# A change to a kernel

A Trainium2 kernel in Tile for eight cores. Each change is traced through the code before it is run; then its result is given, and at the end why.

## The inputs

From the reference program:

~~~python
kernel_name = 'mk_prb_d1_jaxref_r4_1b7da6'
~~~

The reference program's inputs, by name, type and shape, before any split over the cores:

~~~text
L0_attn_hidden_states: bfloat16 [1, 2048, 1024]
L0_attn_in_proj_w: bfloat16 [10304, 1024]
L0_attn_conv_weight: bfloat16 [6144, 4]
L0_attn_conv_bias: bfloat16 [6144]
L0_attn_dt_bias: bfloat16 [64]
L0_attn_A_log: bfloat16 [64]
L0_attn_D: bfloat16 [64]
L0_attn_norm_weight: bfloat16 [4096]
L0_attn_out_proj_w: bfloat16 [1024, 4096]
L0_ffn_W_base: bfloat16 [1024, 1024]
L0_ffn_b_base: bfloat16 [1024]
L0_ffn_W_router: bfloat16 [8, 1024]
L0_ffn_A: bfloat16 [8, 16, 1024]
L0_ffn_B: bfloat16 [8, 1024, 16]
~~~

## The kernel

This version passes the check below. Lines that stand in the diff are not repeated here, as marked.

~~~python
import concourse.bass as bass
import concourse.tile as tile
from concourse import mybir
from concourse.masks import make_identity
BF = mybir.dt.bfloat16
F32 = mybir.dt.float32
ALU = mybir.AluOpType
ACT = mybir.ActivationFunctionType
ALL = ("core_a", "core_b", "hbm")
RG = [list(range(8))]
L = 2048
DM = 1024
W = 512
NW = L // W
T = W // 8
Q = 128
NQ = W // Q
# ... lines 18 to 32 stand in the diff
    nc = tc.nc
    V, S, P, PE, SP = nc.vector, nc.scalar, nc.gpsimd, nc.tensor, nc.sync
    hs = ins["L0_attn_hidden_states"]
    in_w = ins["L0_attn_in_proj_w"]
    cw, cb = ins["L0_attn_conv_weight"], ins["L0_attn_conv_bias"]
    out = outs[0]
# ... lines 39 to 50 stand in the diff
        ident = const.tile([128, 128], BF, name="ident")
        make_identity(nc, ident[:])
        identf = const.tile([128, 128], F32, name="identf")
        make_identity(nc, identf[:])
        tri = const.tile([128, 128], F32, name="tri")
# ... lines 56 to 73 stand in the diff
            inc = cc.remote_dma_broadcast_einops(out, in_, remote_sem=sem, **pattern)
            cc.wait_inc(sem, inc, acquire=[out])
        sstack = ExitStack()
        st = sstack.enter_context(tc.sbuf_pool(name="st", bufs=1))
        xr = []
        for q in range(2):
            t = st.tile([128, DM], BF, name=f"xr{q}")
            for j in range(2):
# ... lines 82 to 89 stand in the diff
            SP.dma_start(out=t[:], in_=in_w[bass.ds(base, 128), :])
            raw[c] = t
        row_base = {c: pid * 512 + (4096 + c * 128) for c in range(4)}
        row_base[4] = pid * 128 + 8192
# ... lines 94 to 107 stand in the diff
        SP.dma_start(out=cwb[:, 0:4, :], in_=cw[bass.ds(pid * 512, 512), :].rearrange("(a p) k -> p a k", p=128))
        SP.dma_start(out=cwb[:, 4, :], in_=cw[bass.ds(pid * 128 + 4096, 128), :])
        SP.dma_start(out=cwb[:, 5, :], in_=cw[bass.ds(pid * 128 + 5120, 128), :])
# ... lines 111 to 146 stand in the diff
            for j in range(2):
                V.bn_stats(stats[:, j, :], xr[q][:, 512 * j:512 * j + 512])
# ... lines 149 to 162 stand in the diff
        def gather_xn(w):
            exchange(xn[w][:], mine[w // 2][:, w % 2], repeat="R p k f -> S p R k f")
        gather_xn(0)
        gather_xn(1)
        win = {}
        flip = [0]
        def evac(dst, src):
            flip[0] += 1
            if flip[0] % 3:
                V.tensor_copy(out=dst, in_=src)
            else:
                S.activation(dst, src, ACT.Copy)
        def transpose_rows(src_of, n, name):
            tp = bank(name, "acc", BF, [128, KT, 128], bufs=2)
# ... lines 177 to 231 stand in the diff
            V.tensor_scalar(out=nm[:], in0=m8[:, 0:1], scalar1=-1.0, scalar2=None, op0=ALU.mult)
            ex = st.tile([128, 9], F32, name="ex", bufs=2)
            S.activation(ex[:, 0:8], lg[:], ACT.Exp, bias=nm[:])
            S.activation(ex[:, 8:9], m8[:, 1:2], ACT.Exp, bias=nm[:])
            den = st.tile([128, 1], F32, name="den", bufs=2)
            V.tensor_scalar(out=den[:], in0=ex[:, 8:9], scalar1=1.0, scalar2=0.5, op0=ALU.add, op1=ALU.mult)
            V.reciprocal(den[:], den[:])
            wt = st.tile([128, 8], F32, name="wt", bufs=2)
            V.scalar_tensor_tensor(out=wt[:], in0=lg[:], scalar=m8[:, 1:2], in1=ex[:, 0:8], op0=ALU.is_ge, op1=ALU.mult)
            V.tensor_scalar(out=wt[:], in0=wt[:], scalar1=den[:], scalar2=None, op0=ALU.mult)
            hw = st.tile([128, 8, 16], BF, name="hw", bufs=2)
            V.tensor_tensor(out=hw[:], in0=hp[:, 0:128].rearrange("p (e r) -> p e r", e=8),
# ... lines 244 to 298 stand in the diff
            S.activation(pr[:, 3, :], acc[:], ACT.Identity, scale=cwf[:, c, 3:4])
            P.tensor_copy(out=carry[:, c, :], in_=h[:, W:W + 3])
            for k in range(3):
                V.tensor_scalar(out=pr[:, k, :], in0=h[:, k:k + W], scalar1=cwf[:, c, k:k + 1], scalar2=None,
                                op0=ALU.mult)
            V.tensor_tensor(out=pr[:, 0:2, :], in0=pr[:, 0:2, :], in1=pr[:, 2:4, :], op=ALU.add)
            V.tensor_tensor(out=conv_out[w][:, c, :], in0=pr[:, 0, :], in1=pr[:, 1, :], op=ALU.add)
# ... lines 306 to 364 stand in the diff
            tp = bank("tps", "tr", BF, [128, 5, 128])
            for c in range(5):
# ... lines 367 to 402 stand in the diff
                    h = 2 * p4 + hh
                    PE.matmul(yp[64 * hh:64 * hh + 64, p4, :], xdt[:, h, :], M[:, h, :], start=True, stop=first)
                if not first:
                    for hh in range(2):
                        h = 2 * p4 + hh
                        PE.matmul(yp[64 * hh:64 * hh + 64, p4, :], state["bf"][:, h, :], ce[:, h, :],
                                  start=False, stop=True)
            if not last:
                sp = bank("sp", "S", F32, [128, 8, 64])
                PE.matmul(sp[:].rearrange("p a b -> p (a b)"), bt[:], xw[:].rearrange("p a b -> p (a b)"),
                          start=True, stop=True)
                if first:
                    sn = state["f"] = wb2.tile([128, 8, 64], F32, name="sn", bufs=1)
                    V.tensor_copy(out=sn[:], in_=sp[:])
                else:
                    sn = state["f"]
                    P.tensor_tensor(out=sn[:], in0=sn[:], in1=eb[:, :, Q - 1:Q].to_broadcast([128, 8, 64]), op=ALU.mult)
                    V.tensor_tensor(out=sn[:], in0=sn[:], in1=sp[:], op=ALU.add)
# ... lines 421 to 502 stand in the diff
~~~

## The check

Each version is built for the chip and then run in the instruction-level simulator with its race detector on. The run must end, and the outputs must be finite and agree with the reference within bounds. A version can fail by a data race, a semaphore race, a deadlock, NaN or inf, wrong values, a read of memory that it has not written, or a refusal by the build. The simulator fills memory that was never written with NaN and refuses most reads of bytes that still belong to an earlier tile. Tile gives a tile its slot at its first write; tiles of one tag take their slots in the order in which the code first writes them, while other ready work may be reordered; a deadlock over slots is found when the kernel is built. The race detector takes semaphore waits and drains, with what follows from them, as order. Queue order serves between TensorE's matmuls and transposes, except in the row-tile case below; on another engine it does not order a compute instruction's write after an earlier compute instruction's read, whatever the distance. It also counts as data races, when nothing orders them, two engines on one PSUM bank and 32-partition quadrant, reads included; two matmuls from different row tiles of one tiling mode into one bank and quadrant; and two Pool instructions in which different Q7 cores both read or both write the same 16 partitions, the cores being counted from each operand's start partition. A wait on an engine's compute instruction covers its earlier compute instructions. Most reads of SBUF or PSUM bytes last written under another tensor's name are refused, padding included.

## Change 1, to the kernel above

~~~diff
--- before.py
+++ after.py
@@ -18,15 +18,17 @@
 KT = DM // 128
 NT = 6
 EPS = 1e-5
-NSEM = 4 + 1 + 4 + 4 + 4
+PIECES = [(0, 0, 4), (1, 0, 4), (2, 0, 4), (3, 0, 2), (3, 2, 1), (3, 3, 1)]
+NSEM = NW + 2 + 2 * len(PIECES)
+EXPS, SILU = "natural_log_exp_and_others", "silu_and_others"
 def input_shard_spec():
     return {
-        "L0_attn_dt_bias": (ALL,),
         "L0_attn_A_log": (ALL,),
         "L0_attn_D": (ALL,),
         "L0_attn_norm_weight": (ALL,),
         "L0_attn_out_proj_w": (None, ALL),
-        "L0_ffn_W_base": (None, ALL),
+        "L0_ffn_W_base": (ALL, None),
+        "L0_ffn_b_base": (ALL,),
         "L0_ffn_B": (None, ALL, None),
     }
 def kernel(tc, ins, outs):
@@ -39,12 +41,16 @@
     pid = SP.partition_id()
     from contextlib import ExitStack
     with ExitStack() as es:
-        es.enter_context(nc.allow_low_precision("bf16 intermediates")) if hasattr(nc, "allow_low_precision") else None
         const = es.enter_context(tc.sbuf_pool(name="const", bufs=1))
         keep = es.enter_context(tc.sbuf_pool(name="keep", bufs=1))
         xn = [keep.tile([128, 8, KT, T], BF, name=f"xn{w}") for w in range(NW)]
-        wo = keep.tile([128, 8, 4, DM], BF, name="wo")
-        recv = [keep.tile([128, 8, 4, T], BF, name=f"recv{w}") for w in range(NW)]
+        recv = [keep.tile([128, 8, NQ, 128], BF, name=f"recv{w}") for w in range(2)]
+        g0 = keep.tile([128, 8, KT, T], BF, name="g0")
+        hwt_all = keep.tile([128, 8, NW, T], BF, name="hwt_all")
+        rdt = keep.tile([128, 8, 2, 8], F32, name="rdt")
+        wo = keep.tile([128, 4, DM], BF, name="wo")
+        wbt = keep.tile([128, KT + 1, 128], BF, name="wbt")
+        resb = keep.tile([128, NW * NQ, 128], BF, name="resb")
         ps = es.enter_context(tc.psum_pool(name="ps", bufs=1))
         def bank(name, tag, dtype=F32, shape=None, bufs=1):
             return ps.tile(shape or [128, 512], dtype, name=name, tag=tag, bufs=bufs)
@@ -56,18 +62,14 @@
         P.memset(tri[:], 1.0)
         P.affine_select(out=tri[:], in_=tri[:], compare_op=ALU.is_ge, fill=0.0, base=0,
                         pattern=[[1, 128]], channel_multiplier=-1)
-        ones = const.tile([128, 128], BF, name="ones")
-        P.memset(ones[:], 1.0 / 512.0)
-        epst = const.tile([128, 1], F32, name="epst")
-        V.memset(epst[:], EPS)
+        one = const.tile([128, 1], BF, name="one")
+        P.memset(one[:], 1.0)
         onet = const.tile([128, 1], F32, name="onet")
         V.memset(onet[:], 1.0)
-        wstack = ExitStack()
-        wbp = wstack.enter_context(tc.sbuf_pool(name="wbp", bufs=1, side="right"))
-        wb = wbp.tile([128, 8, DM + 128], BF, name="wb")
+        wa = es.enter_context(tc.sbuf_pool(name="wa", bufs=2))
         cc = es.enter_context(tc.collective(
             replica_groups=RG, sems=NSEM,
-            shared_outs=[t[:] for t in (*xn, *recv, wo, wb)]))
+            shared_outs=[t[:] for t in (*xn, *recv, g0, hwt_all, rdt)]))
         free_sems = list(cc.sems)
         def exchange(out, in_, **pattern):
             sem = free_sems.pop(0)
@@ -82,8 +84,15 @@
                 SP.dma_start(out=t[64 * j:64 * j + 64, :],
                              in_=hs[0, bass.ds(pid * T + (2 * q + j) * W, T), :])
             xr.append(t)
-        wdt_raw = st.tile([8, DM], BF, name="wdt_raw")
-        SP.dma_start(out=wdt_raw[:], in_=in_w[bass.ds(pid * 8 + 10240, 8), :])
+        dtr_raw = st.tile([72, DM], BF, name="dtr_raw")
+        S.dma_start(out=dtr_raw[0:64, :], in_=in_w[10240:10304, :])
+        S.dma_start(out=dtr_raw[64:72, :], in_=ins["L0_ffn_W_router"][:, :])
+        a_raw = st.tile([128, DM], BF, name="a_raw")
+        S.dma_start(out=a_raw[:], in_=ins["L0_ffn_A"][:, :, :].rearrange("e r d -> (e r) d"))
+        dtb = const.tile([128, 64], BF, name="dtb")
+        S.dma_start(out=dtb[:], in_=ins["L0_attn_dt_bias"][:].partition_broadcast(128))
+        alog = const.tile([128, 8], BF, name="alog")
+        S.dma_start(out=alog[:], in_=ins["L0_attn_A_log"][:].partition_broadcast(128))
         raw = {}
         def load_rows(c, base):
             t = st.tile([128, DM], BF, name=f"raw{c}", tag="raw", bufs=5)
@@ -94,14 +103,7 @@
         row_base[5] = pid * 128 + 9216
         for c in range(4):
             row_base[6 + c] = pid * 512 + c * 128
-        order = [4, 5, 0, 1, 2, 3, 6, 7, 8, 9]
-        for c in order[:2]:
-            load_rows(c, row_base[c])
-        dtb = const.tile([128, 8], BF, name="dtb")
-        SP.dma_start(out=dtb[:], in_=ins["L0_attn_dt_bias"][:].partition_broadcast(128))
-        alog = const.tile([128, 8], BF, name="alog")
-        SP.dma_start(out=alog[:], in_=ins["L0_attn_A_log"][:].partition_broadcast(128))
-        for c in order[2:6]:
+        for c in (4, 5, 0, 1, 2, 3):
             load_rows(c, row_base[c])
         cwb = const.tile([128, NT, 4], BF, name="cwb")
         cbb = const.tile([128, NT], BF, name="cbb")
@@ -111,36 +113,23 @@
         SP.dma_start(out=cbb[:, 0:4], in_=cb[bass.ds(pid * 512, 512)].rearrange("(a p) -> p a", p=128))
         SP.dma_start(out=cbb[:, 4:5], in_=cb[bass.ds(pid * 128 + 4096, 128)].rearrange("(a p) -> p a", p=128))
         SP.dma_start(out=cbb[:, 5:6], in_=cb[bass.ds(pid * 128 + 5120, 128)].rearrange("(a p) -> p a", p=128))
-        for c in order[6:]:
+        for c in (6, 7, 8, 9):
             load_rows(c, row_base[c])
-        wb_raw = st.tile([128, KT, 128], BF, name="wb_raw")
-        SP.dma_start(out=wb_raw[:], in_=ins["L0_ffn_W_base"][:, :].rearrange("(a p) i -> p a i", p=128))
+        wb_raw = st.tile([128, DM], BF, name="wb_raw")
+        SP.dma_start(out=wb_raw[:], in_=ins["L0_ffn_W_base"][:, :])
         bm_raw = st.tile([128, 8, 16], BF, name="bm_raw")
         SP.dma_start(out=bm_raw[:], in_=ins["L0_ffn_B"][:, :, :].rearrange("e o r -> o e r"))
-        a_raw = st.tile([128, DM], BF, name="a_raw")
-        SP.dma_start(out=a_raw[:], in_=ins["L0_ffn_A"][:, :, :].rearrange("e r d -> (e r) d"))
-        r_raw = st.tile([8, DM], BF, name="r_raw")
-        SP.dma_start(out=r_raw[:], in_=ins["L0_ffn_W_router"][:, :])
-        wo_raw = []
-        for i in range(4):
-            t = st.tile([128, KT, 128], BF, name=f"wo_raw{i}", tag="raw", bufs=5)
-            SP.dma_start(out=t[:], in_=ins["L0_attn_out_proj_w"][:, 128 * i:128 * i + 128].rearrange("(a p) i -> p a i", p=128))
-            wo_raw.append(t)
+        wo_raw = st.tile([128, KT, 512], BF, name="wo_raw")
+        SP.dma_start(out=wo_raw[:], in_=ins["L0_attn_out_proj_w"][:, :].rearrange("(a p) i -> p a i", p=128))
         nwb = const.tile([128, 4], BF, name="nwb")
         SP.dma_start(out=nwb[:], in_=ins["L0_attn_norm_weight"][:].rearrange("(a p) -> p a", p=128))
         dsb = const.tile([128, 4], BF, name="dsb")
         for h in range(2):
             SP.dma_start(out=dsb[64 * h:64 * h + 64, :],
                          in_=ins["L0_attn_D"][:].rearrange("(j two) -> two j", two=2)[h, :].partition_broadcast(64))
-        bias = wbp.tile([128, 512], BF, name="bias")
-        for h in range(2):
-            SP.dma_start(out=bias[64 * h:64 * h + 64, :],
-                         in_=ins["L0_ffn_b_base"][512 * h:512 * h + 512].partition_broadcast(64))
-        xres = wbp.tile([128, NW, 512], BF, name="xres")
-        for w in range(NW):
-            for h in range(2):
-                SP.dma_start(out=xres[64 * h:64 * h + 64, w, :],
-                             in_=hs[0, bass.ds(pid * T + w * W, T), 512 * h:512 * h + 512])
+        bias = st.tile([128, 128], BF, name="bias")
+        SP.dma_start(out=bias[:], in_=ins["L0_ffn_b_base"][:].partition_broadcast(128))
+        SP.dma_start(out=resb[:], in_=hs[0, :, bass.ds(pid * 128, 128)].rearrange("(a p) c -> p a c", p=128))
         mine = []
         for q in range(2):
             stats = st.tile([128, 2, 6], F32, name="stats", bufs=2)
@@ -149,14 +138,13 @@
             mv = st.tile([128, 2], F32, name="mv", bufs=2)
             V.bn_aggr(mv[:], stats[:].rearrange("p a b -> p (a b)"))
             rs = st.tile([128, 1], F32, name="rs", bufs=2)
-            S.activation(rs[:], mv[:, 1:2], ACT.Ln, bias=epst[:])
-            S.activation(rs[:], rs[:], ACT.Exp, scale=-0.5)
+            P.tensor_scalar(out=rs[:], in0=mv[:, 1:2], scalar1=EPS, scalar2=-0.5, op0=ALU.add, op1=ALU.pow)
             xq = xr[q]
             V.tensor_scalar(out=xq[:], in0=xr[q][:], scalar1=mv[:, 0:1], scalar2=rs[:], op0=ALU.subtract, op1=ALU.mult)
             tp = bank("tpx", "tr", BF, [128, KT, 2, T])
             for k in range(KT):
                 PE.transpose(tp[:, k, :, :].rearrange("p a b -> p (a b)"), xq[:, 128 * k:128 * k + 128], ident[:])
-            m = wbp.tile([128, 2, KT, T], BF, name=f"mine{q}")
+            m = st.tile([128, 2, KT, T], BF, name=f"mine{q}")
             V.tensor_copy(out=m[:, 0], in_=tp[:, :, 0, :])
             S.activation(m[:, 1], tp[:, :, 1, :], ACT.Copy)
             mine.append(m)
@@ -177,55 +165,46 @@
             for k in range(KT):
                 PE.transpose(tp[:, k, :n], src_of(k), ident[:n, :n])
             return tp
-        wdt = keep.tile([128, KT, 8], BF, name="wdt")
-        tp = transpose_rows(lambda k: wdt_raw[:, 128 * k:128 * k + 128], 8, "tpd")
-        V.tensor_copy(out=wdt[:], in_=tp[:, :, 0:8])
-        for c in order:
+        def make_win(c):
             tp = transpose_rows(lambda k: raw[c][:, 128 * k:128 * k + 128], 128, "tpw")
             win[c] = keep.tile([128, KT, 128], BF, name=f"win{c}")
             evac(win[c][:], tp[:])
-        wbs = st.tile([128, DM + 128], BF, name="wbs")
-        tp = transpose_rows(lambda k: wb_raw[:, k, :], 128, "tpb")
-        evac(wbs[:, 0:DM], tp[:].rearrange("p k a -> p (k a)"))
-        tp = bank("tpm", "acc", BF, [128, KT, 128], bufs=2)
-        PE.transpose(tp[:, 0, :], bm_raw[:].rearrange("p e r -> p (e r)"), ident[:])
-        evac(wbs[:, DM:DM + 128], tp[:, 0, :])
-        exchange(wb[:], wbs[:], repeat="R p f -> S p R f")
-        gather_xn(2)
-        gather_xn(3)
-        nw = const.tile([128, 4], F32, name="nw")
-        V.tensor_copy(out=nw[:], in_=nwb[:])
-        wos = st.tile([128, 4, DM], BF, name="wos")
-        for i in range(4):
-            tp = transpose_rows(lambda k: wo_raw[i][:, k, :], 128, "tpo")
-            V.tensor_scalar(out=wos[:, i, :], in0=tp[:].rearrange("p k a -> p (k a)"), scalar1=nw[:, i:i + 1],
-                            scalar2=None, op0=ALU.mult)
-            exchange(wo[:, :, i, :], wos[:, i, :], repeat="R p f -> S p R f")
+        art = st.tile([128, KT, 200], BF, name="art")
+        tp = transpose_rows(lambda k: dtr_raw[:, 128 * k:128 * k + 128], 72, "tpd")
+        V.tensor_copy(out=art[:, :, 128:200], in_=tp[:, :, 0:72])
+        tp = transpose_rows(lambda k: a_raw[:, 128 * k:128 * k + 128], 128, "tpa")
+        evac(art[:, :, 0:128], tp[:])
+        make_win(4)
+        make_win(5)
+        dtbf = const.tile([128, 64], F32, name="dtbf")
+        V.tensor_copy(out=dtbf[:], in_=dtb[:])
         av = const.tile([128, 8], F32, name="av")
         S.activation(av[:], alog[:], ACT.Exp)
         V.tensor_scalar(out=av[:], in0=av[:], scalar1=-1.0, scalar2=None, op0=ALU.mult)
-        cwf = const.tile([128, NT, 4], F32, name="cwf")
-        V.tensor_copy(out=cwf[:], in_=cwb[:])
-        cbf = const.tile([128, NT], F32, name="cbf")
-        V.tensor_copy(out=cbf[:], in_=cbb[:])
-        dsf = const.tile([128, 4], F32, name="dsf")
-        V.tensor_copy(out=dsf[:], in_=dsb[:])
-        dtbf = const.tile([128, 8], F32, name="dtbf")
-        V.tensor_copy(out=dtbf[:], in_=dtb[:])
-        art = st.tile([128, KT, 136], BF, name="art")
-        tp = transpose_rows(lambda k: a_raw[:, 128 * k:128 * k + 128], 128, "tpa")
-        evac(art[:, :, 0:128], tp[:])
-        tp = transpose_rows(lambda k: r_raw[:, 128 * k:128 * k + 128], 8, "tpr")
-        V.tensor_copy(out=art[:, :, 128:136], in_=tp[:, :, 0:8])
-        hwt = []
+        sdt = st.tile([128, 8, 2, 8], F32, name="sdt")
+        hps = []
         for q in range(2):
-            hp = bank("hp", "misc", F32, [128, 136])
+            hp = bank("hp", "out", F32, [128, 200], bufs=2)
             for k in range(KT):
                 for j in range(2):
                     PE.matmul(hp[64 * j:64 * j + 64, :], mine[q][:, j, k, :], art[:, k, :],
                               start=(k == 0), stop=(k == KT - 1))
+            hps.append(hp)
+            z = st.tile([128, 64], F32, name="z", bufs=2)
+            V.tensor_tensor(out=z[:], in0=hp[:, 128:192], in1=dtbf[:], op=ALU.add)
+            e = st.tile([128, 64], F32, name="ze", bufs=2)
+            V.tensor_scalar(out=e[:], in0=z[:], scalar1=-1.0, scalar2=None, op0=ALU.mult)
+            V.tensor_tensor(out=e[:], in0=e[:], in1=z[:], op=ALU.min)
+            S.activation(e[:], e[:], ACT.Exp)
+            S.activation(e[:], e[:], ACT.Ln, bias=onet[:])
+            V.scalar_tensor_tensor(out=sdt[:, :, q, :], in0=z[:].rearrange("p (s h) -> p s h", s=8), scalar=0.0,
+                                   in1=e[:].rearrange("p (s h) -> p s h", s=8), op0=ALU.max, op1=ALU.add)
+        exchange(rdt[:], sdt[:], rearrange="R p S q h -> S p R q h")
+        hwt = st.tile([128, NW, T], BF, name="hwt")
+        for q in range(2):
+            hp = hps[q]
             lg = st.tile([128, 8], F32, name="lg", bufs=2)
-            V.tensor_copy(out=lg[:], in_=hp[:, 128:136])
+            V.tensor_copy(out=lg[:], in_=hp[:, 192:200])
             m8 = st.tile([128, 8], F32, name="m8", bufs=2)
             V.max(out=m8[:], in_=lg[:])
             nm = st.tile([128, 1], F32, name="nm", bufs=2)
@@ -244,55 +223,70 @@
                             in1=wt[:].unsqueeze(2).to_broadcast([128, 8, 16]), op=ALU.mult)
             tp = bank("tph", "tr", BF, [128, 128])
             PE.transpose(tp[:], hw[:].rearrange("p e r -> p (e r)"), ident[:])
-            t = wbp.tile([128, 2, T], BF, name=f"hwt{q}")
-            V.tensor_copy(out=t[:].rearrange("p a b -> p (a b)"), in_=tp[:])
-            hwt.append(t)
-        sstack.close()
-        wa = es.enter_context(tc.sbuf_pool(name="wa", bufs=2, reuse_waits="tile"))
-        EXPS, SILU = "natural_log_exp_and_others", "silu_and_others"
+            V.tensor_copy(out=hwt[:, 2 * q:2 * q + 2, :].rearrange("p a b -> p (a b)"), in_=tp[:])
+        gather_xn(2)
+        exchange(hwt_all[:], hwt[:], repeat="R p w f -> S p R w f")
+        gather_xn(3)
+        for c in (0, 1, 2, 3):
+            make_win(c)
+        da = const.tile([128, 8, 2, 8], F32, name="da")
+        V.tensor_tensor(out=da[:], in0=rdt[:], in1=av[:].unsqueeze(1).unsqueeze(1).to_broadcast([128, 8, 2, 8]),
+                        op=ALU.mult)
+        ident2 = const.tile([128, 2, 128], F32, name="ident2")
+        tri2 = const.tile([128, 2, 128], F32, name="tri2")
+        P.memset(ident2[:], 1.0)
+        P.memset(tri2[:], 1.0)
+        for b in range(2):
+            for r in range(2):
+                pp = slice(64 * b, 64 * b + 64)
+                for t, ops in ((tri2, (1,)), (ident2, (1, -1))):
+                    for sgn in ops:
+                        P.affine_select(out=t[pp, r, :], in_=t[pp, r, :], compare_op=ALU.is_ge, fill=0.0,
+                                        base=-sgn * 64 * r, pattern=[[sgn, 128]], channel_multiplier=-sgn)
+        def whole(src, mat, name, dst):
+            pt = bank(name, "misc", F32, [128, 2, NQ, 16])
+            for b in range(2):
+                pp = slice(64 * b, 64 * b + 64)
+                view = src[pp].rearrange("p (j r) q h -> p r j (q h)", r=2)
+                for r in range(2):
+                    PE.matmul(pt[:, b], mat[pp, r, :], view[:, r], start=(r == 0), stop=(r == 1))
+            V.tensor_copy(out=dst[:], in_=pt[:])
+        dtc = const.tile([128, 2, NQ, 16], F32, name="dtc")
+        cum = const.tile([128, 2, NQ, 16], F32, name="cum")
+        whole(da, tri2, "cp", cum)
+        whole(rdt, ident2, "dtp", dtc)
+        ct = bank("ct", "misc", F32, [128, 128])
+        PE.transpose(ct[:], cum[:].rearrange("p a b c -> p (a b c)"), identf[:])
+        cts = st.tile([128, 128], F32, name="cts")
+        V.tensor_copy(out=cts[:], in_=ct[:])
+        dram = es.enter_context(tc.tile_pool(name="dram", bufs=1, space=bass.MemoryType.DRAM))
+        dr = dram.tile([128, 128], F32, name="dr")
+        SP.dma_start(out=dr[:], in_=cts[:])
+        def heads(t, w, j):
+            return t[:, w % 2, j, 8 * (w // 2):8 * (w // 2) + 8]
+        cwf = const.tile([128, NT, 4], F32, name="cwf")
+        V.tensor_copy(out=cwf[:], in_=cwb[:])
+        cbf = const.tile([128, NT], F32, name="cbf")
+        V.tensor_copy(out=cbf[:], in_=cbb[:])
+        dsf = const.tile([128, 4], F32, name="dsf")
+        V.tensor_copy(out=dsf[:], in_=dsb[:])
+        nw = const.tile([128, 4], F32, name="nw")
+        V.tensor_copy(out=nw[:], in_=nwb[:])
         carry = const.tile([128, NT, 3], BF, name="carry")
         P.memset(carry[:], 0.0)
-        dram = es.enter_context(tc.tile_pool(name="dram", bufs=2, space=bass.MemoryType.DRAM))
-        conv_out, pend, gates, scal = {}, {}, {}, {}
+        manual = es.enter_context(tc.manual_schedule(engines={mybir.EngineType.Activation}))
+        conv_out, gates = {}, {}
+        es_eb, es_E = {}, {}
         def proj(w, c):
             acc = bank("acc", "acc", bufs=2)
             for k in range(KT):
                 PE.matmul(acc[:], win[c][:, k, :], xn[w][:, :, k, :], start=(k == 0), stop=(k == KT - 1))
             return acc
-        def do_dt(w):
-            dp = bank("dp", "misc", F32, [128, NQ, 8])
-            for j in range(NQ):
-                for k in range(KT):
-                    for r in range(2):
-                        PE.matmul(dp[64 * r:64 * r + 64, j, :], xn[w][:, 2 * j + r, k, :], wdt[:, k, :],
-                                  start=(k == 0), stop=(k == KT - 1))
-            z = wa.tile([128, NQ, 8], F32, name="z")
-            V.tensor_tensor(out=z[:], in0=dp[:], in1=dtbf[:].unsqueeze(1).to_broadcast([128, NQ, 8]), op=ALU.add)
-            e = wa.tile([128, NQ, 8], F32, name="ze")
-            S.activation(e[:], z[:], ACT.Abs)
-            S.activation(e[:], e[:], ACT.Exp, scale=-1.0)
-            S.activation(e[:], e[:], ACT.Ln, bias=onet[:])
-            dt = wa.tile([128, NQ, 8], F32, name="dt")
-            V.scalar_tensor_tensor(out=dt[:], in0=z[:], scalar=0.0, in1=e[:], op0=ALU.max, op1=ALU.add)
-            da = wa.tile([128, NQ, 8], F32, name="da")
-            V.tensor_tensor(out=da[:], in0=dt[:], in1=av[:].unsqueeze(1).to_broadcast([128, NQ, 8]), op=ALU.mult)
-            cp = bank("cp", "misc", F32, [128, NQ * 8])
-            PE.matmul(cp[:], tri[:], da[:].rearrange("p a b -> p (a b)"), start=True, stop=True)
-            cum = wa.tile([128, NQ * 8], F32, name="cum")
-            V.tensor_copy(out=cum[:], in_=cp[:])
-            ct = bank("ct", "misc", F32, [NQ * 8, 128])
-            PE.transpose(ct[:], cum[:], identf[:])
-            cts = wa.tile([NQ * 8, 128], F32, name="cts")
-            V.tensor_copy(out=cts[:], in_=ct[:])
-            dr = dram.tile([NQ * 8, 128], F32, name="dr")
-            SP.dma_start(out=dr[:], in_=cts[:])
-            scal[w] = (dt, cum, dr)
         def unit(w, c):
             if w not in conv_out:
                 conv_out[w] = wa.tile([128, NT, W], BF, name="cv")
-                pend[w] = {}
             acc = proj(w, c)
-            h = wa.tile([128, 3 + W], BF, name="h", bufs=2)
+            h = wa.tile([128, 3 + W], BF, name="h")
             P.tensor_copy(out=h[:, 0:3], in_=carry[:, c, :])
             S.activation(h[:, 3:], acc[:], ACT.Copy)
             pr = wa.tile([128, 4, W], BF, name="pr")
@@ -306,59 +300,71 @@
         def silu(w, c):
             t = conv_out[w]
             S.activation(t[:, c, :], t[:, c, :], ACT.Silu, bias=cbf[:, c:c + 1])
-        def gate_raw(w, c):
+        def gate(w, c):
             if w not in gates:
-                gates[w] = wa.tile([128, 4, W], BF, name="sg", bufs=1)
+                gates[w] = wa.tile([128, 4, W], BF, name="sg")
             acc = proj(w, 6 + c)
-            S.activation(gates[w][:, c, :], acc[:], ACT.Copy)
-        manual = es.enter_context(tc.manual_schedule(engines={mybir.EngineType.Activation}))
-        do_dt(0)
-        S.preload_act_table_set(SILU)
-        for n, c in enumerate((4, 5, 0, 1, 2, 3)):
-            unit(0, c)
-            if n:
-                silu(0, (4, 5, 0, 1, 2, 3)[n - 1])
-        silu(0, 3)
-        S.preload_act_table_set(EXPS)
-        ffn = []
-        for w in range(NW):
-            fp = bank("fp", "fin")
-            m = mine[w // 2]
-            for k in range(KT + 1):
-                for h in range(2):
-                    if k < KT:
-                        lhs = m[:, w % 2, k, :]
-                        rhs = wb[:, k, 512 * h:512 * h + 512]
-                    else:
-                        lhs = hwt[w // 2][:, w % 2, :]
-                        rhs = wb[:, 4 * h:4 * h + 4, DM:DM + 128]
-                    PE.matmul(fp[64 * h:64 * h + 64, :], lhs, rhs, start=(k == 0), stop=(k == KT))
-            f32 = wbp.tile([128, 512], F32, name="f32", bufs=1)
-            V.tensor_tensor(out=f32[:], in0=fp[:], in1=xres[:, w, :], op=ALU.add)
-            f = keep.tile([128, 512], BF, name=f"ffn{w}")
-            P.tensor_tensor(out=f[:], in0=f32[:], in1=bias[:], op=ALU.add)
-            ffn.append(f)
-        wstack.close()
-        wb2 = es.enter_context(tc.sbuf_pool(name="wb2", bufs=2, reuse_waits="tile"))
-        state = {}
-        sends = {}
-        ready = {}
-        def prep(w, j):
-            dt, cum, dr = scal[w]
-            cv = conv_out[w]
-            t0 = j * Q
-            sl = slice(t0, t0 + Q)
+            S.activation(gates[w][:, c, :], acc[:], ACT.Silu)
+        def exps(w, j):
+            row = (w % 2) * 64 + j * 16 + (w // 2) * 8
             cumb = wa.tile([128, 8, Q], F32, name="cumb")
-            SP.dma_start(out=cumb[:], in_=dr[8 * j:8 * j + 8, :].partition_broadcast(128))
-            eb = wb2.tile([128, 8, Q], BF, name="eb")
+            SP.dma_start(out=cumb[:], in_=dr[row:row + 8, :].partition_broadcast(128))
+            eb = wa.tile([128, 8, Q], BF, name="eb", bufs=6)
             S.activation(eb[:], cumb[:], ACT.Exp)
             P.tensor_tensor(out=cumb[:], in0=cumb[:],
-                            in1=cum[:, 8 * j:8 * j + 8].unsqueeze(2).to_broadcast([128, 8, Q]), op=ALU.subtract)
+                            in1=heads(cum, w, j).unsqueeze(2).to_broadcast([128, 8, Q]), op=ALU.subtract)
             P.affine_select(out=cumb[:], in_=cumb[:], compare_op=ALU.is_ge, fill=-1.0e30, base=0,
                             pattern=[[0, 8], [1, Q]], channel_multiplier=-1)
-            E = wb2.tile([128, 8, Q], BF, name="E")
+            es_eb[w, j] = eb
+            E = wa.tile([128, 8, Q], BF, name="E", bufs=6)
+            es_E[w, j] = (E, cumb)
+        def exps2(w, j):
+            E, cumb = es_E[w, j]
             S.activation(E[:], cumb[:], ACT.Exp)
-            dx = wb2.tile([128, 4, Q], BF, name="dx", bufs=1)
+        S.preload_act_table_set(EXPS)
+        order = (4, 5, 0, 1, 2, 3)
+        for n, c in enumerate(order):
+            unit(0, c)
+            if n < 4:
+                exps(0, n)
+            if 0 < n < 5:
+                exps2(0, n - 1)
+        S.preload_act_table_set(SILU)
+        for c in order:
+            silu(0, c)
+        for c in (6, 7, 8, 9):
+            make_win(c)
+            gate(0, c - 6)
+        tp = transpose_rows(lambda k: wb_raw[:, 128 * k:128 * k + 128], 128, "tpb")
+        V.tensor_copy(out=wbt[:, 0:KT, :], in_=tp[:])
+        tp = bank("tpm", "acc", BF, [128, 128], bufs=2)
+        PE.transpose(tp[:], bm_raw[:].rearrange("p e r -> p (e r)"), ident[:])
+        V.tensor_copy(out=wbt[:, KT, :], in_=tp[:])
+        for i in range(4):
+            tp = transpose_rows(lambda k: wo_raw[:, k, 128 * i:128 * i + 128], 128, "tpo")
+            V.tensor_scalar(out=wo[:, i, :], in0=tp[:].rearrange("p k a -> p (k a)"), scalar1=nw[:, i:i + 1],
+                            scalar2=None, op0=ALU.mult)
+        P.tensor_tensor(out=resb[:], in0=resb[:], in1=bias[:].unsqueeze(1).to_broadcast([128, NW * NQ, 128]),
+                        op=ALU.add)
+        def ffn(w):
+            fp = bank("fp", "out", F32, [128, NQ, 128], bufs=2)
+            for t in range(NQ):
+                for k in range(KT + 1):
+                    for r in range(2):
+                        lhs = xn[w][:, 2 * t + r, k, :] if k < KT else hwt_all[:, 2 * t + r, w, :]
+                        PE.matmul(fp[64 * r:64 * r + 64, t, :], lhs, wbt[:, k, :], start=(k == 0), stop=(k == KT))
+            rw = resb[:, NQ * w:NQ * w + NQ, :]
+            V.tensor_tensor(out=rw, in0=fp[:], in1=rw, op=ALU.add)
+        ffn(0)
+        sstack.close()
+        wb2 = es.enter_context(tc.sbuf_pool(name="wb2", bufs=2, reuse_waits="tile"))
+        state, ready, sends = {}, {}, {}
+        piece_of = {(w, j): (n, w, j0, nj) for n, (w, j0, nj) in enumerate(PIECES) for j in range(j0, j0 + nj)}
+        def prep(w, j):
+            cv = conv_out[w]
+            sl = slice(j * Q, j * Q + Q)
+            eb, E = es_eb[w, j], es_E[w, j][0]
+            dx = wb2.tile([128, 4, Q], BF, name="dx")
             for p4 in range(4):
                 P.tensor_scalar(out=dx[:, p4, :], in0=cv[:, p4, sl], scalar1=dsf[:, p4:p4 + 1], scalar2=0.0,
                                 op0=ALU.mult, op1=ALU.add)
@@ -367,36 +373,29 @@
                 PE.transpose(tp[:, c, :], cv[:, c, sl], ident[:])
             xdt = wb2.tile([128, 8, 64], BF, name="xdt")
             V.tensor_tensor(out=xdt[:], in0=tp[:, 0:4, :].rearrange("p a (b c) -> p (a b) c", b=2),
-                            in1=dt[:, j, :].unsqueeze(2).to_broadcast([128, 8, 64]), op=ALU.mult)
+                            in1=heads(dtc, w, j).unsqueeze(2).to_broadcast([128, 8, 64]), op=ALU.mult)
             bt = wb2.tile([128, 128], BF, name="bt")
             S.activation(bt[:], tp[:, 4, :], ACT.Copy)
             cbp = bank("cbp", "misc", F32, [128, 128])
             PE.matmul(cbp[:], cv[:, 4, sl], cv[:, 5, sl], start=True, stop=True)
             cbs = wb2.tile([128, 128], BF, name="cbs")
             S.activation(cbs[:], cbp[:], ACT.Copy)
+            M = wb2.tile([128, 8, Q], BF, name="M")
+            V.tensor_tensor(out=M[:], in0=E[:], in1=cbs[:].unsqueeze(1).to_broadcast([128, 8, Q]), op=ALU.mult)
             first = (w == 0 and j == 0)
             last = (w == NW - 1 and j == NQ - 1)
             ce = xw = None
             if not first:
-                ce = wb2.tile([128, 8, Q], BF, name="ce", bufs=1)
+                ce = wb2.tile([128, 8, Q], BF, name="ce")
                 V.tensor_tensor(out=ce[:], in0=eb[:], in1=cv[:, 5, sl].unsqueeze(1).to_broadcast([128, 8, Q]),
                                 op=ALU.mult)
             if not last:
                 xw = wb2.tile([128, 8, 64], BF, name="xw")
-                V.tensor_tensor(out=xw[:], in0=xdt[:], in1=E[:, :, Q - 1:Q].to_broadcast([128, 8, 64]), op=ALU.mult)
-            M = E
-            V.tensor_tensor(out=M[:], in0=E[:], in1=cbs[:].unsqueeze(1).to_broadcast([128, 8, Q]), op=ALU.mult)
+                P.tensor_tensor(out=xw[:], in0=xdt[:], in1=E[:, :, Q - 1:Q].to_broadcast([128, 8, 64]), op=ALU.mult)
             ready[w, j] = (eb, dx, xdt, bt, M, ce, xw)
         def main(w, j):
             eb, dx, xdt, bt, M, ce, xw = ready.pop((w, j))
             first, last = ce is None, xw is None
-            half, jj = j // 2, j % 2
-            if j == 0:
-                sends[w] = wb2.tile([128, 8, 4, T], BF, name="send", bufs=1)
-            if jj == 0:
-                state["y"] = wb2.tile([128, 4, 256], BF, name="y", bufs=1)
-                state["ysq"] = wb2.tile([128, 4, 256], BF, name="ysq", bufs=1)
-            y, ysq = state["y"], state["ysq"]
             yp = bank("yp", "Y", F32, [128, 4, Q])
             for p4 in range(4):
                 for hh in range(2):
@@ -421,82 +420,102 @@
                 sb = wb2.tile([128, 8, 64], BF, name="sb")
                 V.tensor_copy(out=sb[:], in_=sn[:])
                 state["bf"] = sb
-            ysl = slice(jj * Q, jj * Q + Q)
-            V.tensor_tensor(out=y[:, :, ysl], in0=yp[:], in1=dx[:], op=ALU.add)
-        def square(w, j):
-            ysl = slice((j % 2) * Q, (j % 2) * Q + Q)
-            S.activation(state["ysq"][:, :, ysl], state["y"][:, :, ysl], ACT.Square)
-        def post(w, half):
-            y, ysq, send = state["y"], state["ysq"], sends[w]
-            vp = bank("vp", "var", F32, [128, 256])
-            for p4 in range(4):
-                PE.matmul(vp[:], ones[:], ysq[:, p4, :], start=(p4 == 0), stop=(p4 == 3))
-            rf = wb2.tile([128, 256], F32, name="rf", bufs=1)
-            S.activation(rf[:], vp[:], ACT.Ln, bias=epst[:])
-            rb = wb2.tile([128, 256], BF, name="rb", bufs=1)
-            S.activation(rb[:], rf[:], ACT.Exp, scale=-0.5)
-            V.tensor_tensor(out=y[:], in0=y[:], in1=gates[w][:, :, 256 * half:256 * half + 256], op=ALU.mult)
-            V.tensor_tensor(out=send[:, 4 * half:4 * half + 4, :, :].rearrange("p s i t -> p i s t"),
-                            in0=y[:].rearrange("p i (s t) -> p i s t", s=4),
-                            in1=rb[:].rearrange("p (s t) -> p s t", s=4).unsqueeze(1).to_broadcast([128, 4, 4, T]),
-                            op=ALU.mult)
-            if half == 1:
-                exchange(recv[w][:], send[:], rearrange="R p S i t -> S p R i t")
-        def do_final(w):
-            fp = bank("fo", "fin")
+            y = wb2.tile([128, 4, Q], BF, name="y")
+            V.tensor_tensor(out=y[:], in0=yp[:], in1=dx[:], op=ALU.add)
+            yg = wb2.tile([128, 4, Q], BF, name="yg")
+            V.tensor_tensor(out=yg[:], in0=y[:], in1=gates[w][:, :, j * Q:j * Q + Q], op=ALU.mult)
+            state[w, j] = (y, yg)
+        def post(w, j):
+            n, _, j0, nj = piece_of[w, j]
+            y, yg = state.pop((w, j))
+            if j == j0:
+                sends[n] = wb2.tile([128, 8, nj, 128], BF, name="send", tag="send", bufs=2,
+                                    padded_shape=[128, 8, NQ, 128])
+            send = sends[n]
+            ysq = wb2.tile([128, 4, Q], BF, name="ysq")
+            S.activation(ysq[:], y[:], ACT.Square)
+            vp = bank("vp", "misc", F32, [128, 1])
+            for i in range(4):
+                PE.matmul(vp[:], ysq[:, i, :], one[:], start=(i == 0), stop=(i == 3))
+            rs = wb2.tile([128, 1], F32, name="rsd")
+            V.tensor_scalar(out=rs[:], in0=vp[:], scalar1=1.0 / 512.0, scalar2=EPS, op0=ALU.mult, op1=ALU.add)
+            P.tensor_scalar(out=rs[:], in0=rs[:], scalar1=0.0, scalar2=-0.5, op0=ALU.add, op1=ALU.pow)
+            for h in range(2):
+                op = bank("op", "out", F32, [128, 4, 128], bufs=2)
+                for i in range(4):
+                    PE.matmul(op[:].rearrange("p a b -> p (a b)"), yg[:, i, :], wo[:, i, 512 * h:512 * h + 512],
+                              start=(i == 0), stop=(i == 3))
+                dst = send[:, 4 * h:4 * h + 4, j - j0, :]
+                if h == 0:
+                    V.tensor_scalar(out=dst, in0=op[:], scalar1=rs[:], scalar2=None, op0=ALU.mult)
+                else:
+                    S.activation(dst, op[:], ACT.Identity, scale=rs[:])
+            if j == j0 + nj - 1:
+                r = recv[w % 2][:, :, j0:j0 + nj, :]
+                exchange(r, send[:], rearrange="R p S t c -> S p R t c")
+        def final(n):
+            w, j0, nj = PIECES[n]
+            fp = bank("fo", "out", F32, [128, nj, 128], bufs=2)
             for r in range(8):
-                for i in range(4):
-                    for h in range(2):
-                        PE.matmul(fp[64 * h:64 * h + 64, :], recv[w][:, r, i, :], wo[:, r, i, 512 * h:512 * h + 512],
-                                  start=(r == 0 and i == 0), stop=(r == 7 and i == 3))
-            o = wb2.tile([128, 512], BF, name="o", bufs=1)
-            V.tensor_tensor(out=o[:], in0=fp[:], in1=ffn[w][:], op=ALU.add)
-            g = xn[w][:].rearrange("p r k t -> p r (k t)")
-            exchange(g, o[:], repeat="R p f -> S p R f")
-            for h in range(2):
-                SP.dma_start(
-                    out=out[0, w * W:(w + 1) * W, 512 * h:512 * h + 512].rearrange("(r t) c -> t r c", r=8),
-                    in_=g[64 * h:64 * h + 64, :, :])
+                PE.matmul(fp[:].rearrange("p a b -> p (a b)"), ident[:],
+                          recv[w % 2][:, r, j0:j0 + nj, :].rearrange("p a b -> p (a b)"),
+                          start=(r == 0), stop=(r == 7))
+            o = wb2.tile([128, nj, 128], BF, name="o", tag="o", padded_shape=[128, NQ, 128])
+            V.tensor_tensor(out=o[:], in0=fp[:], in1=resb[:, NQ * w + j0:NQ * w + j0 + nj, :], op=ALU.add)
+            buf = xn[w - 1] if w else g0
+            g = buf[:].rearrange("p r k t -> p (r k t)")[:, 1024 * j0:1024 * (j0 + nj)].rearrange(
+                "p (r t c) -> p r t c", r=8, t=nj)
+            exchange(g, o[:], repeat="R p t c -> S p R t c")
+            for t in range(nj):
+                t0 = w * W + (j0 + t) * 128
+                SP.dma_start(out=out[0, t0:t0 + 128, :].rearrange("p (r c) -> p r c", r=8), in_=g[:, :, t, :])
         prep(0, 0)
         for w in range(NW):
             more = w + 1 < NW
             for j in range(NQ):
-                if j == 0 and more:
-                    do_dt(w + 1)
                 if j < NQ - 1:
                     prep(w, j + 1)
-                if j == 2:
-                    post(w, 0)
                 main(w, j)
                 if j == 0:
+                    if w:
+                        post(w - 1, NQ - 1)
                     if more:
-                        unit(w + 1, 4)
-                        unit(w + 1, 5)
-                    gate_raw(w, 0)
-                    gate_raw(w, 1)
+                        S.preload_act_table_set(EXPS)
+                        for c in order[:3]:
+                            unit(w + 1, c)
                 elif j == 1:
+                    post(w, 0)
                     if more:
-                        unit(w + 1, 0)
-                        unit(w + 1, 1)
-                    gate_raw(w, 2)
-                    gate_raw(w, 3)
-                    S.preload_act_table_set(SILU)
-                    S.activation(gates[w][:], gates[w][:], ACT.Silu)
+                        exps(w + 1, 0)
+                        unit(w + 1, order[3])
+                        exps(w + 1, 1)
+                        exps2(w + 1, 0)
+                        unit(w + 1, order[4])
+                        exps2(w + 1, 1)
+                        unit(w + 1, order[5])
+                    if w:
+                        final(w - 1)
+                elif j == 2:
+                    post(w, 1)
                     if more:
-                        for c in (4, 5, 0, 1):
+                        exps(w + 1, 2)
+                        gate_acc = None
+                        exps(w + 1, 3)
+                        exps2(w + 1, 2)
+                        exps2(w + 1, 3)
+                        S.preload_act_table_set(SILU)
+                        for c in order:
                             silu(w + 1, c)
-                    S.preload_act_table_set(EXPS)
-                elif j == 2 and more:
-                    unit(w + 1, 2)
-                    unit(w + 1, 3)
-                    S.preload_act_table_set(SILU)
-                    silu(w + 1, 2)
-                    silu(w + 1, 3)
-                    S.preload_act_table_set(EXPS)
-                elif j == 3 and more:
-                    prep(w + 1, 0)
-                square(w, j)
-            post(w, 1)
-            if w >= 1:
-                do_final(w - 1)
-        do_final(NW - 1)
+                        gate(w + 1, 0)
+                        ffn(w + 1)
+                    else:
+                        final(3)
+                else:
+                    post(w, 2)
+                    if more:
+                        for c in range(1, 4):
+                            gate(w + 1, c)
+                        prep(w + 1, 0)
+        post(NW - 1, NQ - 1)
+        final(4)
+        final(5)
~~~

### Trace

1. Hunks in order.
   - Constants: `NSEM = NW + 2 + 2 * len(PIECES)`; the shard specs of dt_bias, W_base and b_base change.
   - Pools: `keep` gets two recv tiles, g0, hwt_all, rdt, wo, wbt and resb. `allow_low_precision` goes. `wa` opens before `st`, and `wbp` goes.
   - Loads: a_raw, dtb and alog move to the ScalarE queue, where dtr_raw is new; wo_raw and bias change shape, and resb is new.
   - Norm: Ln/Exp is replaced by a Pool `pow`; `mine` moves to `st`.
   - Projection: `art` widens to 200 columns, hp takes tag "out" with two buffers, and sdt is exchanged into rdt.
   - New block: tri2, ident2, `whole`, dtc, cum, one dr tile.
   - Loops: exps/exps2/gate/ffn; prep, main and post per chunk; `final(n)` per piece; new interleaving.

2. Semaphores. NSEM = 4 + 2 + 12 = 18. Calls of `exchange`: gather_xn 4, rdt 1, hwt_all 1, post 6 (one per piece), final 6, total 18. `free_sems.pop(0)` never meets an empty list.

3. PSUM. Tags are acc 2, tr 1, misc 1, out 2, Y 1, S 1, which is 8 banks. "fin" and "var" are gone. The largest tiles, `[128, KT, 128]` BF and `[128, NQ, 128]` F32, are 2048 bytes each.

4. SBUF, in bytes per partition.
   - keep: xn 32768, recv 16384, g0 8192, hwt_all 4096, rdt 512, wo 8192, wbt 2304, resb 4096, win 20480; sum 97024.
   - const: about 5792 with 32-byte padding.
   - wa: cv 12288, h 2112, pr 8192, sg 8192, cumb 8192, eb 12288, E 12288; sum 63552.
   - wb2: dx 2048, xdt 2048, bt 512, cbs 512, M 4096, ce 4096, xw 2048, sn 2048, sb 2048, y 2048, yg 2048, send 16384, ysq 2048, o 2048, rsd 64; sum 44096.
   - The total is 210464 against about 212,800, so about 2,300 remain. The `st` phase is about 40 KB instead of wb2 and is smaller. It fits on the printed lines.

5. Does tag "raw" with 5 slots lock? The write order is 4, 5, 0, 1, 2, 3, 6, 7, 8, 9, and `make_win` consumes in the same order. Load 3 waits for make_win(4), which needs raw[4], ident and an acc bank, behind tpd and tpa. Load 9 waits for make_win(2), which stands before the gates. dtr_raw and a_raw are on another queue. No cycle appears.

6. Do cumb (2 slots) and the manual ScalarE order lock? Prologue: exps(0,0); exps(0,1), exps2(0,0); exps(0,2), exps2(0,1); exps(0,3), exps2(0,2); exps2(0,3). The third cumb needs exps2(0,0), which ScalarE issues earlier. In the main loop exps 2 and 3 follow exps2 0 and 1. eb and E, with 6 slots, are freed by prep/main of the running window. y has two buffers, and `post(w, j)` runs after `main(w, j + 1)`, so two are live and the third write follows a post. This closes.

7. Do the pieces line up? post(3,1) at w=3, j=2 sends piece 3, then `final(3)` runs. post(3,2) at j=3 sends piece 4, and post(3,3) sends piece 5; finals 4 and 5 follow. recv[1] for window 3 is sent at j=2, after final(1) at w=2, j=1. g for window 1 reuses xn[0], whose readers proj(0) and ffn(0) come earlier. Window 0 uses g0.

8. Is dt indexed correctly? rdt has partition 64*(w%2)+t, slot R, q = w//2. With R = 2j + r, the position is 128j + 64r + t. tri2 keeps i − p − 64r ≥ 0, which is the cumulative sum over both halves. dr row = 64*(w%2) + 16j + 8*(w//2) + h agrees with the flattening of cum. Values are right.

9. How do the matmuls of `whole` sit in the array? The lines are
   `pt = bank(name, "misc", F32, [128, 2, NQ, 16])`,
   `view = src[pp].rearrange(...)`,
   `PE.matmul(pt[:, b], mat[pp, r, :], view[:, r], start=(r == 0), stop=(r == 1))`.
   - b=0: both operands start at partition 0 with K=64, so row tile 0. The output is columns 0–63 of pt on all 128 partitions, four quadrants.
   - b=1: both operands start at partition 64 with K=64, so row tile 64. The output is columns 64–127 of the same pt on all 128 partitions.
   
   pt is 512 bytes per partition, hence one bank. The sequence is (0,0), (0,1), (1,0), (1,1), with nothing on another engine between. The accumulation bits are safe in queue order, since b=0 ends before b=1's start.

10. Does something order (0,1) before (1,0)? Both are TensorE instructions, and their only relation is sharing pt; the columns are disjoint. Tile gives two TensorE instructions queue order only and generates no wait. The Trainium skill's PSUM page says that different row tiles may not access one PSUM bank at the same time, that software must synchronise them, and that two such writes into one bank and quadrant raise a collision. Its TensorE page says that matmuls on different row groups run concurrently. The row tiles share one mode (64 rows by 128 columns). The check names this pair as a data race. The only wait after it is the V.tensor_copy of pt, which comes after all four. So the pair (0,1) and (1,0) is unordered on every schedule, in `whole(da, tri2, ...)` and again in `whole(rdt, ident2, ...)`.

11. Do other split matmuls share this? hp and ffn write `fp[64*r:64*r+64, ...]` with K=128: different column tiles and different quadrants. yp with M[:, h, :] is likewise column-split. Only `whole` splits K.

12. Pool work nearby: `P.memset(tri2[:], 1.0)` starts at partition 0, so core 4 writes partitions 64–79. `P.affine_select(out=t[pp, r, :]...)` with b=1 starts at 64, so core 0 writes the same partitions. Whether a wait stands between the two depends on what Tile emits for one engine, so this is a possible second race of the same kind.

13. Build refusals. `pow` on Pool and `padded_shape` are new names; the Trainium skill does not say that either is refused. Pool operands are all in SBUF (mv, rs, xdt, E, cumb, resb). With `allow_low_precision` gone, the printed lines hold no bf16 reduction or accumulator output: bn_stats, max and matmul sums are F32. Nothing printed forces a refusal.

14. Weighing. Semaphores, banks, space, slots and indices close. The row-tile pair in `whole` is certain on any schedule and is met early, before window 0. The Pool pair is only possible. The forecast is a data race through a PSUM bank conflict between two matmuls of different row tiles.

Verdict before the run: it fails with a data race (chance of passing: 7 in 100).

### Result

The version was refused by the build.

~~~text
AssertionError: tensor_scalar on nc.gpsimd: op0=add and op1=pow must each be one of bypass, add, subtract, mult, max, min, is_equal, is_gt, is_ge, is_le, is_lt, the Pool engine's TENSOR_SCALAR op set (neuron-cc: NCC_IXCG966 "Instruction engine check failed (Pool)"; a bit-vector op pair is a Vector-engine-only form there, NCC_IBIR766). not_equal and the bit-vector ops run on nc.vector.tensor_scalar; divide, pow, mod and abs_max on neither engine's tensor_scalar
~~~

## Trying a fix

The message refuses op0=add with op1=pow on nc.gpsimd, and says pow is on neither engine's tensor_scalar. The change set this off when it replaced Ln/Exp: `rs` from `mv[:, 1:2]` in the norm, and again `rs` in `post`. Both need another inverse square root. A VectorE add followed by ScalarE Ln and Exp(scale=-0.5) supplies it. `post(w, 2)` then stood under the SILU table, so it follows the gates and an EXPS preload; the other posts already run under EXPS. Behind the refusal stand the fault of step 10 and the only possible one of step 12: row tiles 0 and 64 share `pt`, and Pool writes partitions 64 up from starts 0 and 64. One `misc` tile per half, copied out between, and VectorE-built masks mend these.

~~~diff
--- before.py
+++ after.py
@@ -139,5 +139,7 @@
             V.bn_aggr(mv[:], stats[:].rearrange("p a b -> p (a b)"))
             rs = st.tile([128, 1], F32, name="rs", bufs=2)
-            P.tensor_scalar(out=rs[:], in0=mv[:, 1:2], scalar1=EPS, scalar2=-0.5, op0=ALU.add, op1=ALU.pow)
+            V.tensor_scalar(out=rs[:], in0=mv[:, 1:2], scalar1=EPS, scalar2=None, op0=ALU.add)
+            S.activation(rs[:], rs[:], ACT.Ln)
+            S.activation(rs[:], rs[:], ACT.Exp, scale=-0.5)
             xq = xr[q]
             V.tensor_scalar(out=xq[:], in0=xr[q][:], scalar1=mv[:, 0:1], scalar2=rs[:], op0=ALU.subtract, op1=ALU.mult)
@@ -235,21 +237,20 @@
         ident2 = const.tile([128, 2, 128], F32, name="ident2")
         tri2 = const.tile([128, 2, 128], F32, name="tri2")
-        P.memset(ident2[:], 1.0)
-        P.memset(tri2[:], 1.0)
-        for b in range(2):
-            for r in range(2):
-                pp = slice(64 * b, 64 * b + 64)
-                for t, ops in ((tri2, (1,)), (ident2, (1, -1))):
-                    for sgn in ops:
-                        P.affine_select(out=t[pp, r, :], in_=t[pp, r, :], compare_op=ALU.is_ge, fill=0.0,
-                                        base=-sgn * 64 * r, pattern=[[sgn, 128]], channel_multiplier=-sgn)
+        V.memset(ident2[:], 0.0)
+        V.memset(tri2[:], 0.0)
+        V.memset(tri2[64:128, 0, 64:128], 1.0)
+        for t, s in ((tri2, tri), (ident2, identf)):
+            V.tensor_copy(out=t[0:64, 0, :], in_=s[0:64, :])
+            V.tensor_copy(out=t[0:64, 1, 64:128], in_=s[0:64, 0:64])
+            V.tensor_copy(out=t[64:128, 0, 0:64], in_=s[64:128, 64:128])
+            V.tensor_copy(out=t[64:128, 1, :], in_=s[64:128, :])
         def whole(src, mat, name, dst):
-            pt = bank(name, "misc", F32, [128, 2, NQ, 16])
             for b in range(2):
+                pt = bank(name, "misc", F32, [128, NQ, 16])
                 pp = slice(64 * b, 64 * b + 64)
                 view = src[pp].rearrange("p (j r) q h -> p r j (q h)", r=2)
                 for r in range(2):
-                    PE.matmul(pt[:, b], mat[pp, r, :], view[:, r], start=(r == 0), stop=(r == 1))
-            V.tensor_copy(out=dst[:], in_=pt[:])
+                    PE.matmul(pt[:], mat[pp, r, :], view[:, r], start=(r == 0), stop=(r == 1))
+                V.tensor_copy(out=dst[:, b], in_=pt[:])
         dtc = const.tile([128, 2, NQ, 16], F32, name="dtc")
         cum = const.tile([128, 2, NQ, 16], F32, name="cum")
@@ -440,5 +441,6 @@
             rs = wb2.tile([128, 1], F32, name="rsd")
             V.tensor_scalar(out=rs[:], in0=vp[:], scalar1=1.0 / 512.0, scalar2=EPS, op0=ALU.mult, op1=ALU.add)
-            P.tensor_scalar(out=rs[:], in0=rs[:], scalar1=0.0, scalar2=-0.5, op0=ALU.add, op1=ALU.pow)
+            S.activation(rs[:], rs[:], ACT.Ln)
+            S.activation(rs[:], rs[:], ACT.Exp, scale=-0.5)
             for h in range(2):
                 op = bank("op", "out", F32, [128, 4, 128], bufs=2)
@@ -512,8 +514,10 @@
                         final(3)
                 else:
-                    post(w, 2)
                     if more:
                         for c in range(1, 4):
                             gate(w + 1, c)
+                        S.preload_act_table_set(EXPS)
+                    post(w, 2)
+                    if more:
                         prep(w + 1, 0)
         post(NW - 1, NQ - 1)
~~~

No pow remains, and every Ln or Exp in the main loop stands under EXPS. The single misc slot makes each half of whole wait for the preceding VectorE copy, so row tiles cannot overlap. The masks keep their values and add no bytes; banks stay at eight. At most two y tiles still live. Risks are the narrow margin of about 2,300 bytes, padded_shape, collective ordering and table handling, all hidden so far by the early refusal. Chance of passing: 50 in 100.

The patched version passed the check.

The pass confirms that the build accepts the Ln/Exp form; nothing ran on a chip. The patch cures the refusal. It gives up the Pool root and any overlap between the halves of `whole`. Full-height masks with zero rows would also remove the row-tile pair, since every matmul would then span all 128 rows. "the other posts already run under EXPS" is false: before the patch, `post(w - 1, NQ - 1)` followed SILU gates, and every post of window 3 stood under SILU too, since that window has no preload. The patch's new EXPS preload covers all of these. No run tested the fault of step 10 alone, so that hunk is unproven.

## Why change 1 failed

The deciding rule is the builder's own, printed in the refusal: each engine's `tensor_scalar` has a closed set of ops, so moving either line from `P` to `V` would not have helped. Before the change the norm took this root on ScalarE with `ACT.Ln` and `ACT.Exp`, and `post` did the same, so the rule never came into play.

On a chip. The build refuses this version, so no program exists and nothing reaches a chip.

The trace in hindsight. Step 13 went wrong: it took the absence of a rule against `pow` on Pool for permission. The printed code gave a hint, since the kernel before the change avoided `pow` for this very quantity, and the other Pool `tensor_scalar` in the diff, the one for `dx`, uses only mult and add. A refusal comes before any simulated fault, so this had to be settled first.

The row-tile pair of steps 9 and 10 never ran, because the build refused first. The patched version no longer has it: each half of `whole` has its own tile in the one `misc` slot, and the second waits for the copy of the first. The Pool pair of step 12 was only raised as a doubt. The patched version builds those masks on VectorE, so its pass says nothing of that pattern.

Step 14 and the verdict inherited the mistake: they were right that the version fails, but named a data race where the build refuses first. The closings on semaphores, slots and indices fit the pass, although the patch reorders `post(w, 2)` behind the gates and adds table preloads. Step 4's space total is untouched by the patch, which adds no tile to SBUF.

To carry over. When a change moves arithmetic to another engine's instruction, check each op of the pair against that engine's accepted set before tracing races; `pow` is refused in `tensor_scalar` on Pool and on Vector alike.
